# A change to a kernel

A Trainium2 kernel in raw Bass. Each change is traced through the code before it is run; then its result is given, and at the end why.

## The inputs

From the reference program:

~~~python
kernel_name = 'mk_xattn_ffn_d1_seqx_r4_1ec210'
~~~

The reference program's inputs, by name, type and shape:

~~~text
x: float32 [4, 512, 512]
ctx_512: float32 [4, 1601, 128]
L0_xattn_Wq: float32 [2048, 512]
L0_xattn_w_kc_q: float32 [16, 128, 384]
L0_xattn_w_kc_kv: float32 [16, 128, 128]
L0_xattn_W_qr: float32 [16, 384, 64]
L0_xattn_W_kr: float32 [16, 128, 64]
L0_xattn_Wo: float32 [512, 2048]
L0_ffn_router_w: float32 [512, 8]
L0_ffn_router_b: float32 [8]
L0_ffn_expert_w: float32 [8, 512, 512]
L0_ffn_expert_b: float32 [8, 512]
L0_ffn_proj_w: float32 [512, 512]
L0_ffn_proj_b: float32 [512]
L0_ffn_norm_w: float32 [512]
~~~

## The kernel

This version passes the check below. Parts that the changes do not touch are left out, as marked.

~~~python
from contextlib import ExitStack
import numpy as np
import concourse.bass as bass
from concourse import mybir
F32 = mybir.dt.float32
F32R = mybir.dt.float32r
U32 = mybir.dt.uint32
ACT = mybir.ActivationFunctionType
ALU = mybir.AluOpType
AX = mybir.AxisListType
P = 128
B, S, D = 4, 512, 512
L, C = 1601, 128
H, K, CQ, R = 16, 128, 384, 64
E = 8
LT = (L + P - 1) // P
LR = L - (LT - 1) * P
ST = S // P
KD = D // P
QT = CQ // P
CH = 402
CHUNKS = [(c * CH, min(CH, L + 1 - c * CH), min(CH, L - c * CH)) for c in range(4)]
GROUPS = [range(4 * g, min(4 * g + 4, LT)) for g in range(4)]
HW = S // 2
# ... lines 25 to 45 stand in the diff
    with eng.Fori(1, H // 2) as i:
        for p in (0, 1):
            step(i, p, i * 2 + p, False)
def build(nc, x, kv, w_first, w_fold, w_score, router_w, router_b, expert_w, expert_b, proj_w,
          proj_b, norm_w, rope_q, rope_k, iota, out):
    with ExitStack() as ctx:
        sem = lambda name: ctx.enter_context(nc.semaphore(name))
        x1_dram = nc.dram_tensor("x1_scratch", (P, NT, D), F32).ap()
        fold_g = nc.dram_tensor("g_scratch", (H, P, CQ), F32).ap()
        fold_o = nc.dram_tensor("wo_scratch", (H, P, D), F32).ap()
        folds_stored = sem("folds_stored")
        x1_stored = sem("x1_stored")
        with ExitStack() as mem:
            fold_weights(nc, mem, sem, w_fold, w_score, fold_g, fold_o, folds_stored)
        with ExitStack() as mem:
            attention(nc, mem, sem, x, kv, w_first, fold_g, fold_o, rope_q, rope_k, folds_stored,
# ... lines 62 to 65 left out
def fold_weights(nc, mem, sem, w_fold, w_score, fold_g, fold_o, folds_stored):
    sb = lambda name, shape, dt=F32: mem.enter_context(nc.sbuf_tensor(name, shape, dt))
# ... lines 68 to 70 left out
    bank = [mem.enter_context(nc.psum_tensor(f"fold_ps{i}", [P, 512], F32)) for i in range(4)]
    loaded, made_g, made_o = [sem("fold_loaded0"), sem("fold_loaded1")], sem("made_g"), sem("made_o")
    copied_g, copied_o = sem("copied_g"), sem("copied_o")
    with nc.Block() as block:
        @block.sync
        def _(sp):
            def step(i, p, n, first):
                if p == 0 and not first:
                    sp.wait_ge(made_o, i * 2)
                sp.dma_start(fold_in[p][:], w_fold[bass.ds(n, 1)].rearrange("a p n -> (a p) n")).then_inc(loaded[p], 16)
                sp.dma_start(score_in[p][:], w_score[bass.ds(n, 1)].rearrange("a p n -> (a p) n")).then_inc(loaded[p], 16)
# ... lines 82 to 97 left out
        def _(dve):
            def step(i, p, n, first):
                dve.wait_ge(made_g, n + 1)
                if p == 0 and not first:
                    dve.wait_ge(folds_stored, i * 64)
                nc.vector.tensor_copy(fold_out[p][:, 0:CQ], bank[2 * p][:, 0:CQ]).then_inc(copied_g, 1)
            pairs(dve, step)
        @block.scalar
        def _(act):
            def step(i, p, n, first):
                act.wait_ge(made_o, n + 1)
                if p == 0 and not first:
                    act.wait_ge(folds_stored, i * 64)
                nc.scalar.activation(fold_out[p][:, CQ:CQ + D], bank[2 * p + 1][:], ACT.Copy).then_inc(copied_o, 1)
                act.wait_ge(copied_o, n + 1)
                act.wait_ge(copied_g, n + 1)
                act.dma_start(fold_g[bass.ds(n, 1)].rearrange("a p n -> (a p) n"), fold_out[p][:, 0:CQ]).then_inc(folds_stored, 16)
                act.dma_start(fold_o[bass.ds(n, 1)].rearrange("a p n -> (a p) n"), fold_out[p][:, CQ:CQ + D]).then_inc(folds_stored, 16)
            pairs(act, step)
def attention(nc, mem, sem, x, kv, w_first, fold_g, fold_o, rope_q, rope_k, folds_stored, x1_dram,
              x1_stored):
    sb = lambda name, shape, dt=F32: mem.enter_context(nc.sbuf_tensor(name, shape, dt))
# ... lines 120 to 127 stand in the diff
    qc = [pair(f"qc{p}", [P, S]) for p in (0, 1)]
    ctxT = pair("ctxT", [P, S])
# ... lines 130 to 138 stand in the diff
    turned_q = sb("turned_q", [P, QT, S])
    ident = sb("ident", [P, P])
    mx = sb("mx", [P, 4])
    nmax = sb("nmax", [P, 2, ST])
    sums = sb("sums", [P, 2, ST, 4])
    rsum = sb("rsum", [P, 1])
    recip = sb("recip", [P, 2, ST])
    stats = sb("stats", [P, ST, 6])
    mv = sb("mv", [P, ST, 2])
    var = sb("var", [P, ST])
    std = sb("std", [P, ST])
# ... lines 150 to 156 stand in the diff
    score_bank = psum("score_bank", [P, 4, 512])
# ... lines 158 to 171 stand in the diff
    pv_done, ctx_hi, ctx_lo = sem("pv_done"), sem("ctx_hi"), sem("ctx_lo")
    qa_ready, qa_hi, qa_lo = sem("qa_ready"), sem("qa_hi"), sem("qa_lo")
    qb_ready, rope_mult, rope_sum = sem("qb_ready"), sem("rope_mult"), sem("rope_sum")
    rope_hi, rope_lo = sem("rope_hi"), sem("rope_lo")
    qc_ready, qc_hi, qc_lo = sem("qc_ready"), sem("qc_hi"), sem("qc_lo")
    op_ready, op_done = sem("op_ready"), sem("op_done")
    f32 = lambda ap: ap.bitcast(F32)
# ... lines 179 to 225 stand in the diff
            def low(out, full, high):
                return nc.gpsimd.tensor_tensor(out, full, f32(high), ALU.subtract)
# ... lines 228 to 233 stand in the diff
            def rope_low(n, m):
                pool.wait_ge(rope_hi, n * 3 + (m + 1))
                low(qr[1][:, m, :], straight[:, m, :], qr[0][:, m, :]).then_inc(rope_lo, 1)
# ... lines 237 to 261 stand in the diff
                nc.tensor.matmul(out, w[0], xx[0], start=first, stop=False)
                nc.tensor.matmul(out, w[0], xx[1], start=False, stop=False)
                return nc.tensor.matmul(out, w[1], xx[0], start=False, stop=last)
            def chain_a(n, part):
                if part[0] == 0:
                    pe.wait_ge(wq_lo, n + 1)
                for k in part:
                    w = [t[:, k * P:(k + 1) * P] for t in wq]
                    mm = split_product(item_bank[:], w, [t[:, k, :] for t in xnT], k == 0, k == KD - 1)
                if part[-1] == KD - 1:
# ... lines 272 to 288 stand in the diff
                lo, width, _ = CHUNKS[c]
                if t == 0 and c == 0:
                    pe.wait_ge(qc_lo, at.n + 1)
# ... lines 292 to 294 left out
                split_product(score_bank[:, c, 0:width], q, [k[:, lo:lo + width] for k in kvT], True, True).then_inc(scores_ready, 1)
            def turn(n, h, t, g, added=None):
# ... lines 297 to 299 left out
                if not (h == 0 and t == 0 and g < 2):
                    pe.wait_ge(e_lo, n * 16 + (4 * t + g - 1))
                if added is not None:
                    pe.wait_ge(op_done, added)
# ... lines 304 to 307 left out
            def context(n, half, part, first=False):
                out = ctx_bank[:, half * HW:(half + 1) * HW]
                if part == 0:
                    pe.wait_ge(e_lo, n * 16 + (8 * half + 8))
# ... lines 312 to 314 left out
                for lt in range(LT):
                    rows = min(P, L - lt * P)
                    mm = nc.tensor.matmul(out, kvl[kp][0:rows, lt, :], eT[half][ep][0:rows, lt, :],
                                          start=(part == 0 and lt == 0), stop=(part == 2 and lt == LT - 1))
                if part == 2:
                    mm.then_inc(pv_done, 1)
            def project(at, j):
                n = at.n - 1
                if j == 0:
# ... lines 324 to 335 stand in the diff
                    for c in range(4):
# ... lines 337 to 345 stand in the diff
                        if at.has(1):
                            chain_a(n + 1, range(0, KD))
                    if t == 1:
                        if at.has(1):
                            chain_b(n + 1, 0)
                        if at.has(-1):
                            context(n - 1, 1, 0)
# ... lines 353 to 398 stand in the diff
                return nc.scalar.activation(out, in_, ACT.Copy)
            def chain_hi(n, m):
                act.wait_ge(rope_sum, n * 3 + (m + 1))
                hi(qr[0][:, m, :], straight[:, m, :]).then_inc(rope_hi, 1)
            def turn_hi(n, h, t, g):
                act.wait_ge(e_turned, n * 16 + (4 * t + g + 1))
                half, k = t // 2, len(GROUPS[g])
                rows = P if g < 3 else LR
# ... lines 407 to 412 stand in the diff
                hi(ctxT[0][:, cols], ctx_bank[:, cols]).then_inc(ctx_hi, 1)
# ... lines 414 to 419 stand in the diff
                        if t == 0 and at.has(-1):
# ... lines 421 to 431 stand in the diff
                    if at.has(0):
                        act.wait_ge(nmax_ready, n * 4 + (t + 1))
                        for c, (lo, _, width) in enumerate(CHUNKS):
                            nc.scalar.activation(e32[t % 2][:, lo:lo + width], score_bank[:, c, 0:width], ACT.Exp,
                                                 bias=nmax[:, at.p, t:t + 1],
                                                 accum_out=sums[:, at.p, t, c:c + 1]).then_inc(exp_done, 1)
# ... lines 438 to 479 stand in the diff
                return nc.vector.tensor_tensor(out, full, f32(high), ALU.subtract)
            def chain_rope(n, m, first=False):
                dve.wait_ge(qb_ready, n * 3 + (m + 1))
                if m == 0 and not first:
                    dve.wait_ge(rope_lo, n * 3)
                nc.vector.tensor_tensor(straight[:, m, :], item_bank[:], cos_q[:, m, :], ALU.mult)
                if m < 2:
                    nc.vector.tensor_tensor(turned_q[:, 1 - m, :], item_bank[:], sin_q[:, m, :], ALU.mult).then_inc(rope_mult, 1)
                else:
                    nc.vector.tensor_tensor(turned_q[64:P, m, :], item_bank[0:64, :], sin_q[0:64, m, :], ALU.mult)
                    nc.vector.tensor_tensor(turned_q[0:64, m, :], item_bank[64:P, :], sin_q[64:P, m, :], ALU.mult).then_inc(rope_mult, 1)
            def turn_lo(n, t, g):
# ... lines 492 to 495 left out
                low(eT[half][1][0:rows, 4 * g:4 * g + k, cols], turn_bank[g % 2][0:rows, 0:k, :],
                    eT[half][0][0:rows, 4 * g:4 * g + k, cols]).then_inc(e_lo, 1)
            def reciprocal(n, p, t):
                dve.wait_ge(exp_done, n * 16 + (4 * t + 4))
                nc.vector.tensor_reduce(rsum[:], sums[:, p, t, :], AX.X, ALU.add).then_inc(sum_done, 1)
                dve.wait_ge(sum_done, n * 4 + (t + 1))
                nc.vector.reciprocal(recip[:, p, t:t + 1], rsum[:]).then_inc(recip_done, 1)
            def context_lo(n, half):
                dve.wait_ge(ctx_hi, n * 2 + (half + 1))
                cols = slice(half * HW, (half + 1) * HW)
                low(ctxT[1][:, cols], ctx_bank[:, cols], ctxT[0][:, cols]).then_inc(ctx_lo, 1)
            def add_output(n, p, j, first):
                dve.wait_ge(op_ready, n * 4 + (j + 1))
# ... lines 509 to 519 stand in the diff
                            nc.vector.tensor_reduce(mx[:, c:c + 1], score_bank[:, c, 0:width], AX.X, ALU.max).then_inc(max_part, 1)
                        if t > 0 and at.has(0):
                            turn_lo(n, t - 1, c)
# ... lines 523 to 526 left out
                        nc.vector.tensor_reduce(nmax[:, at.p, t:t + 1], mx[:], AX.X, ALU.max, negate=True).then_inc(nmax_ready, 1)
                    if t > 0 and at.has(0):
# ... lines 529 to 550 stand in the diff
                            low(qc[1 - at.p][1][:], item_bank[:], qc[1 - at.p][0][:]).then_inc(qc_lo, 1)
# ... lines 552 to 607 stand in the diff
    pair = lambda name, shape: (sb(name + "_hi", shape, F32R), sb(name + "_lo", shape, F32R))
    ew = pair("ew", [P, E * KD, D])
    pw = pair("pw", [P, KD, D])
# ... lines 611 to 615 left out
    rw_in, lane, ident = sb("rw_in", [P, KD, E]), sb("lane", [P, E]), sb("ident2", [P, P])
# ... lines 617 to 622 left out
    stats, mv, var, std, rstd = col(0, 6), col(6, 2), col(8), col(9), col(10)
# ... lines 624 to 706 left out
            def turn(bank, src, done):
                for k in range(KD):
                    mm = nc.tensor.transpose(bank[:, k, :], src[:, k * P:(k + 1) * P], ident[:])
                mm.then_inc(done, 1)
# ... lines 711 to 748 left out
            def hi(out_ap, in_):
                return nc.scalar.activation(out_ap, in_, ACT.Copy)
# ... lines 751 to 793 left out
            def low(out_ap, full, high):
                return nc.vector.tensor_tensor(out_ap, full, f32(high), ALU.subtract)
# ... lines 796 to 814 left out
                def step(i, ins):
                    ins.then_inc(s["route_step"], 1)
                    dve.wait_ge(s["route_step"], n * 9 + (i + 1))
# ... lines 818 to 827 left out
                def step(i, ins):
                    ins.then_inc(s["route_step"], 1)
                    dve.wait_ge(s["route_step"], n * 9 + (i + 1))
# ... lines 831 to 901 left out
    return np.repeat(np.sin(f), 2, axis=-1), np.repeat(np.cos(f), 2, axis=-1)
def _layout(inputs):
    a = {k: np.asarray(v) for k, v in inputs.items()}
    order = np.r_[0:128, 192:320, 128:192, 320:384]
    wq = a["L0_xattn_Wq"].reshape(H, K, KD, P).transpose(0, 3, 2, 1).reshape(H, P, D)
    w_first = np.concatenate([wq, a["L0_xattn_w_kc_q"][:, :, order]], axis=2)
    wo = a["L0_xattn_Wo"].reshape(D, H, K).transpose(1, 2, 0)
# ... lines 909 to 911 left out
    sin, cos = _rope(S, CQ)
    pack = lambda t: t.T.reshape(QT, P, S).transpose(1, 0, 2)
    partner = np.r_[192:320, 0:128, 320:384, 128:192]
# ... lines 915 to 923 stand in the diff
    iota = np.broadcast_to(np.arange(E, dtype=np.float32), (P, E))
    return {"x": a["x"], "kv": a["ctx_512"], "w_first": w_first, "w_fold": w_fold, "w_score": w_score,
# ... lines 926 to 938 left out
~~~

## The check

Each version is built for the chip and then run in the instruction-level simulator with its race detector on. The run must end, and the outputs must be finite and agree with the reference within bounds. A version can fail by a data race, a semaphore race, a deadlock, NaN or inf, wrong values, a read of memory that it has not written, or a refusal by the build. The simulator fills memory that was never written with NaN and refuses most reads of bytes that still belong to an earlier tile. The race detector takes semaphore waits and drains, with what follows from them, as order. Queue order serves between TensorE's matmuls and transposes, except in the row-tile case below; on another engine it does not order a compute instruction's write after an earlier compute instruction's read, whatever the distance. It also counts as data races, when nothing orders them, two engines on one PSUM bank and 32-partition quadrant, reads included; two matmuls from different row tiles of one tiling mode into one bank and quadrant; and two Pool instructions in which different Q7 cores both read or both write the same 16 partitions, the cores being counted from each operand's start partition. A wait on an engine's compute instruction covers its earlier compute instructions. Most reads of SBUF or PSUM bytes last written under another tensor's name are refused, padding included.

## Change 1, to the kernel above

~~~diff
--- before.py
+++ after.py
@@ -25,21 +25,27 @@
 NT = B * ST
 LN_EPS, RMS_EPS = 1e-5, 1e-6
 WQ = D + CQ
+OUT_STAGE = (2, 2, 3, 3)
 AK = 2
 class Place:
-    def __init__(self, h, n, p):
-        self.h, self.n, self.p = h, n, p
+    def __init__(self, h, n, p, stored=None, next_batch=None):
+        self.h, self.n, self.p, self.stored, self.next_batch = h, n, p, stored, next_batch
     def has(self, d):
         return self.h is None or 0 <= self.h + d < H
-def heads_of(eng, b, step):
+def heads_of(eng, b, step, first=True, last=True):
     n0 = b * H
     for h in (0, 1):
-        step(Place(h, n0 + h, h % 2))
+        step(Place(h, n0 + h, h % 2, stored=None if first else b))
     with eng.Fori(1, H // 2 - 1) as i:
         for p in (0, 1):
             step(Place(None, n0 + i * 2 + p, p))
     for h in range(H - 2, H + 1):
-        step(Place(h, n0 + h, h % 2))
+        step(Place(h, n0 + h, h % 2, next_batch=None if last else b + 1))
+def batches(eng, step):
+    step(0, True, False)
+    with eng.Fori(1, B - 1) as b:
+        step(b, False, False)
+    step(B - 1, False, True)
 def pairs(eng, step):
     for p in (0, 1):
         step(0, p, p, True)
@@ -120,8 +126,11 @@
     pair = lambda name, shape: (sb(name + "_hi", shape, F32R), sb(name + "_lo", shape, F32R))
     kvT = pair("kvT", [P, LT * P])
     kvl = pair("kvl", [P, LT, C])
+    with ExitStack() as shared:
+        kv_in = shared.enter_context(nc.sbuf_tensor("kv_in", [P, LT, C], F32))
     xnT = pair("xnT", [P, KD, S])
-    wq = pair("wq", [P, WQ + CQ])
+    wq = pair("wq", [P, D])
+    wr = pair("wr", [P, 2 * CQ])
     wo = pair("wo", [P, D])
     qk = pair("qk", [P, S])
     qr = pair("qr", [P, QT, S])
@@ -130,9 +139,11 @@
     e32 = [sb(f"e32_{p}", [P, L + 1]) for p in (0, 1)]
     x1 = sb("x1", [P, ST, D])
     xn = [sb(f"xn{p}", [P, D]) for p in (0, 1)]
-    kv_in = sb("kv_in", [P, LT, C])
-    wq_in = sb("wq_in", [P, WQ + CQ])
+    wq_in = sb("wq_in", [P, D])
+    wr_in = sb("wr_in", [P, 2 * CQ])
     wo_in = sb("wo_in", [P, D])
+    x_next = sb("x_next", [P, ST, D])
+    trig_k = sb("trig_k", [P, 2, LT, C // 2])
     cos_q = sb("cos_q", [P, QT, S])
     sin_q = sb("sin_q", [P, QT, S])
     straight = sb("straight", [P, QT, S])
@@ -150,7 +161,6 @@
     rstd = sb("rstd", [P, ST])
     with ExitStack() as shared:
         sh = lambda name, shape: shared.enter_context(nc.sbuf_tensor(name, shape, F32))
-        cos_k, sin_k = sh("cos_k", [P, LT, C]), sh("sin_k", [P, LT, C])
         kv_r, kv_t = sh("kv_r", [P, LT, C]), sh("kv_t", [P, LT, C])
     eT = [pair(f"eT{f}", [P, LT, HW]) for f in (0, 1)]
     psum = lambda name, shape: mem.enter_context(nc.psum_tensor(name, shape, F32))
@@ -158,14 +168,16 @@
     turn_bank = [psum(f"turn_bank{i}", [P, 4, P]) for i in (0, 1)]
     ctx_bank = psum("ctx_bank", [P, S])
     item_bank = psum("item_bank", [P, 512])
-    tables_in, kv_loaded, krope_in, x_in = sem("tables_in"), sem("kv_loaded"), sem("krope_in"), sem("x_in")
-    wq_loaded, wo_loaded = sem("wq_loaded"), sem("wo_loaded")
+    tables_in, kv_loaded, x_in = sem("tables_in"), sem("kv_loaded"), sem("x_in")
+    rotary_in = sem("rotary_in")
+    wq_loaded, wr_loaded, wo_loaded = sem("wq_loaded"), sem("wr_loaded"), sem("wo_loaded")
     ident_zero, ident_ready, pad_ready = sem("ident_zero"), sem("ident_ready"), sem("pad_ready")
     stat_made, var_ready, eps_added, std_ready, rstd_ready, xn_ready = (sem("stat_made"), sem("var_ready"),
         sem("eps_added"), sem("std_ready"), sem("rstd_ready"), sem("xn_ready"))
     kv_mult, kv_roped, kv_hi, kv_lo = sem("kv_mult"), sem("kv_roped"), sem("kv_hi"), sem("kv_lo")
     pro_turned, pro_hi, pro_lo = sem("pro_turned"), sem("pro_hi"), sem("pro_lo")
     wq_hi, wq_lo, wo_hi, wo_lo = sem("wq_hi"), sem("wq_lo"), sem("wo_hi"), sem("wo_lo")
+    wr_hi, wr_lo = sem("wr_hi"), sem("wr_lo")
     scores_ready, max_part, nmax_ready = sem("scores_ready"), sem("max_part"), sem("nmax_ready")
     exp_done, sum_done, recip_done = sem("exp_done"), sem("sum_done"), sem("recip_done")
     e_turned, e_hi, e_lo = sem("e_turned"), sem("e_hi"), sem("e_lo")
@@ -179,47 +191,57 @@
     with nc.Block() as block:
         @block.sync
         def _(sp):
-            sp.dma_start(cos_q[:], rope_q[0]).then_inc(tables_in, 16)
-            sp.dma_start(sin_q[:], rope_q[1]).then_inc(tables_in, 16)
-            sp.wait_ge(pad_ready, 1)
-            sp.wait_ge(folds_stored, 32 * H)
             one = lambda t, h: t[bass.ds(h, 1)].rearrange("a p n -> (a p) n")
-            def load_batch(b, first):
+            def load_inputs(b, first):
+                if not first:
+                    sp.wait_ge(op_done, b * 64 - 60)
+                sp.dma_start(x_next[:], x[bass.ds(b, 1)].rearrange("a (t p) d -> p (a t) d", p=P)).then_inc(x_in, 16)
+                if first:
+                    sp.dma_start(trig_k[:], rope_k).then_inc(rotary_in, 16)
+                sp.wait_ge(pad_ready, b + 1)
                 kv_b = kv[bass.ds(b, 1)]
-                if not first:
-                    sp.wait_ge(kv_mult, b * 3)
                 sp.dma_start(kv_in[:, 0:LT - 1, :], kv_b[:, 0:(LT - 1) * P].rearrange("a (t p) c -> p (a t) c", p=P)).then_inc(kv_loaded, 16)
                 sp.dma_start(kv_in[0:LR, LT - 1, :], kv_b[:, (LT - 1) * P:L].rearrange("a p c -> (a p) c")).then_inc(kv_loaded, 16)
-                if not first:
-                    sp.wait_ge(pv_done, b * 2 * H)
-                sp.dma_start(cos_k[:], rope_k[0]).then_inc(krope_in, 16)
-                sp.dma_start(sin_k[:], rope_k[1]).then_inc(krope_in, 16)
-                if not first:
-                    sp.wait_ge(x1_stored, b * 16)
-                sp.dma_start(x1[:], x[bass.ds(b, 1)].rearrange("a (t p) d -> p (a t) d", p=P)).then_inc(x_in, 16)
-                def load_first(h, free):
+            def load_weights(b, first, last):
+                def load_query(h, free):
                     if free is not None:
                         sp.wait_ge(wq_lo, free)
-                    sp.dma_start(wq_in[:, 0:WQ], one(w_first, h)).then_inc(wq_loaded, 16)
-                    sp.dma_start(wq_in[:, WQ:WQ + CQ], one(fold_g, h)).then_inc(wq_loaded, 16)
+                    sp.dma_start(wq_in[:], one(w_first, h)[:, 0:D]).then_inc(wq_loaded, 16)
+                def load_rotary(h, free):
+                    if free is not None:
+                        sp.wait_ge(wr_lo, free)
+                    sp.dma_start(wr_in[:, 0:CQ], one(w_first, h)[:, D:WQ]).then_inc(wr_loaded, 16)
+                    sp.dma_start(wr_in[:, CQ:2 * CQ], one(fold_g, h)).then_inc(wr_loaded, 16)
                 def load_out(h, free):
                     if free is not None:
                         sp.wait_ge(wo_lo, free)
                     sp.dma_start(wo_in[:], one(fold_o, h)).then_inc(wo_loaded, 16)
-                load_first(0, None if first else b * H)
-                load_first(1, b * H + 1)
-                load_out(0, None if first else b * H)
-                with sp.Fori(2, H) as h:
-                    load_first(h, b * H + h)
-                    load_out(h - 1, b * H + h - 1)
-                load_out(H - 1, b * H + H - 1)
-            load_batch(0, True)
-            with sp.Fori(1, B) as b:
-                load_batch(b, False)
+                n0 = b * H
+                load_query(0, None if first else n0)
+                load_rotary(0, None if first else n0)
+                load_query(1, n0 + 1)
+                load_rotary(1, n0 + 1)
+                load_query(2, n0 + 2)
+                load_rotary(2, n0 + 2)
+                load_query(3, n0 + 3)
+                load_out(0, None if first else n0)
+                with sp.Fori(2, H - 2) as h:
+                    load_rotary(h + 1, n0 + h + 1)
+                    load_query(h + 2, n0 + h + 2)
+                    load_out(h - 1, n0 + h - 1)
+                load_rotary(H - 1, n0 + H - 1)
+                if not last:
+                    load_inputs(b + 1, False)
+                for h in range(H - 3, H):
+                    load_out(h, n0 + h)
+            load_inputs(0, True)
+            sp.dma_start(cos_q[:], rope_q[0]).then_inc(tables_in, 16)
+            sp.dma_start(sin_q[:], rope_q[1]).then_inc(tables_in, 16)
+            sp.wait_ge(folds_stored, 32 * H)
+            batches(sp, load_weights)
         @block.gpsimd
         def _(pool):
             nc.gpsimd.memset(ident[:], 0.0).then_inc(ident_zero, 1)
-            nc.gpsimd.memset(kv_in[:, LT - 1, :], 0.0).then_inc(pad_ready, 1)
             pool.wait_ge(ident_zero, 1)
             nc.gpsimd.affine_select(out=ident[:], in_=ident[:], compare_op=ALU.not_equal, fill=1.0, base=0,
                                     pattern=[[-1, P]], channel_multiplier=1).then_inc(ident_ready, 1)
@@ -228,6 +250,9 @@
             def first_low(n):
                 pool.wait_ge(wq_hi, n + 1)
                 low(wq[1][:], wq_in[:], wq[0][:]).then_inc(wq_lo, 1)
+            def rotary_low(n):
+                pool.wait_ge(wr_hi, n + 1)
+                low(wr[1][:], wr_in[:], wr[0][:]).then_inc(wr_lo, 1)
             def rope(n, m):
                 pool.wait_ge(rope_mult, n * 3 + max(2, m + 1))
                 nc.gpsimd.tensor_tensor(straight[:, m, :], straight[:, m, :], turned_q[:, m, :], ALU.add).then_inc(rope_sum, 1)
@@ -237,25 +262,26 @@
             def head(at):
                 n = at.n
                 if at.has(1):
+                    rotary_low(n + 1)
+                if at.has(-1):
+                    pool.wait_ge(wo_hi, n)
+                    low(wo[1][:], wo_in[:], wo[0][:]).then_inc(wo_lo, 1)
+                if at.has(2):
+                    first_low(n + 2)
+                if at.has(1):
                     rope(n + 1, 0)
                     rope(n + 1, 1)
                     rope_low(n + 1, 0)
                     rope_low(n + 1, 1)
                     rope(n + 1, 2)
                     rope_low(n + 1, 2)
-                if at.has(2):
-                    first_low(n + 2)
-                if at.has(0):
-                    pool.wait_ge(wo_hi, n + 1)
-                    low(wo[1][:], wo_in[:], wo[0][:]).then_inc(wo_lo, 1)
-            with pool.Fori(0, B) as b:
+            def batch(b, first, last):
                 n0 = b * H
                 first_low(n0)
-                for m in range(QT):
-                    rope(n0, m)
-                    rope_low(n0, m)
+                rotary_low(n0)
                 first_low(n0 + 1)
                 heads_of(pool, b, head)
+            batches(pool, batch)
         @block.tensor
         def _(pe):
             def split_product(out, w, xx, first, last):
@@ -272,17 +298,18 @@
                     mm.then_inc(qa_ready, 1)
             def chain_b(n, m):
                 if m == 0:
+                    pe.wait_ge(wr_lo, n + 1)
                     pe.wait_ge(qa_lo, n + 1)
                 else:
                     pe.wait_ge(rope_mult, n * 3 + m)
-                w = [t[:, D + m * P:D + (m + 1) * P] for t in wq]
+                w = [t[:, m * P:(m + 1) * P] for t in wr]
                 split_product(item_bank[:], w, [t[:] for t in qk], True, True).then_inc(qb_ready, 1)
             def chain_c(n):
                 pe.wait_ge(rope_mult, n * 3 + 3)
                 for m in range(QT):
                     if m != 1:
                         pe.wait_ge(rope_lo, n * 3 + max(2, m + 1))
-                    w = [t[:, WQ + m * P:WQ + (m + 1) * P] for t in wq]
+                    w = [t[:, CQ + m * P:CQ + (m + 1) * P] for t in wr]
                     mm = split_product(item_bank[:], w, [t[:, m, :] for t in qr], m == 0, m == QT - 1)
                 mm.then_inc(qc_ready, 1)
             def scores(at, t, c):
@@ -324,12 +351,16 @@
                     pe.wait_ge(wo_lo, n + 1)
                 if j % 2 == 0:
                     pe.wait_ge(ctx_lo, n * 2 + (j // 2 + 1))
-                if at.has(0):
-                    pe.wait_ge(e_lo, at.n * 16 + ((j + 7) if j < 2 else (j + 9)))
+                if at.has(0) or OUT_STAGE[j] == 0:
+                    pe.wait_ge(e_lo, at.n * 16 + (4 * OUT_STAGE[j] - 1 + j % 2))
                 elif j >= 2:
                     pe.wait_ge(op_done, n * 4 + (j - 1))
                 out = turn_bank[j % 2][:].rearrange("p k c -> p (k c)")
                 split_product(out, [t[:, j * P:(j + 1) * P] for t in ctxT], [t[:] for t in wo], True, True).then_inc(op_ready, 1)
+            def outputs_before(n, t, bank, any_before):
+                before, heads = (t - 1, 1) if t > 0 else (ST - 1, 2)
+                those = [j for j in range(ST) if OUT_STAGE[j] == before and j % 2 == bank]
+                return n * 4 + (those[-1] + 1 - heads * 4) if those and any_before else None
             def head(at):
                 n = at.n
                 for t in range(ST):
@@ -337,9 +368,9 @@
                         if at.has(0):
                             scores(at, t, c)
                         if t > 0 and at.has(0):
-                            turn(n, at.h, t - 1, c, n * 4 + (c - 3) if t == 3 and c < 2 and at.has(-1) else None)
+                            turn(n, at.h, t - 1, c, outputs_before(n, t, c, at.has(-1)))
                         if t == 0 and at.has(-1):
-                            turn(n - 1, None, ST - 1, c, n * 4 + (c - 5) if c < 2 and at.has(-2) else None)
+                            turn(n - 1, None, ST - 1, c, outputs_before(n, 0, c, at.has(-2)))
                     if t == 0:
                         if at.has(-1):
                             context(n - 1, 0, 2)
@@ -353,46 +384,54 @@
                             context(n - 1, 1, 1)
                         if at.has(1):
                             chain_b(n + 1, 1)
-                    if t == 2:
                         if at.has(-1):
                             context(n - 1, 1, 2)
+                    if t == 2:
+                        if at.has(1):
+                            chain_b(n + 1, 2)
+                        if at.has(-1):
                             project(at, 0)
                             project(at, 1)
-                        if at.has(1):
-                            chain_b(n + 1, 2)
+                        if at.has(0):
+                            context(n, 0, 0, at.h == 0)
                     if t == 3:
                         if at.has(1):
                             chain_c(n + 1)
-                        if at.has(0):
-                            context(n, 0, 0, at.h == 0)
                         if at.has(-1):
                             project(at, 2)
                             project(at, 3)
                         if at.has(0):
                             context(n, 0, 1)
-            pe.wait_ge(ident_ready, 1)
-            with pe.Fori(0, B) as b:
-                for g in range(8):
-                    if g >= 2:
-                        pe.wait_ge(pro_lo, b * 8 + (g - 1))
-                    if g < 4:
-                        pe.wait_ge(xn_ready, b * 4 + (g + 1))
-                        for k in range(KD):
-                            mm = nc.tensor.transpose(turn_bank[g % 2][:, k, :], xn[g % 2][:, k * P:(k + 1) * P], ident[:])
-                    else:
-                        if g == 4:
-                            pe.wait_ge(kv_roped, b + 1)
-                        for i, lt in enumerate(GROUPS[g - 4]):
-                            mm = nc.tensor.transpose(turn_bank[g % 2][:, i, :], kv_r[:, lt, :], ident[:])
-                    mm.then_inc(pro_turned, 1)
+            def turn_inputs(b, first, g):
+                if g >= 2:
+                    pe.wait_ge(pro_lo, b * 8 + (g - 1))
+                elif not first:
+                    pe.wait_ge(op_done, b * 64 + (g - 1))
+                if g < 4:
+                    pe.wait_ge(xn_ready, b * 4 + (g + 1))
+                    for k in range(KD):
+                        mm = nc.tensor.transpose(turn_bank[g % 2][:, k, :], xn[g % 2][:, k * P:(k + 1) * P], ident[:])
+                else:
+                    if g == 4:
+                        pe.wait_ge(kv_roped, b * 2 + 2)
+                    for i, lt in enumerate(GROUPS[g - 4]):
+                        mm = nc.tensor.transpose(turn_bank[g % 2][:, i, :], kv_r[:, lt, :], ident[:])
+                mm.then_inc(pro_turned, 1)
+            def batch(b, first, last):
                 n0 = b * H
-                pe.wait_ge(pro_lo, b * 8 + 8)
+                for g in range(4):
+                    turn_inputs(b, first, g)
+                pe.wait_ge(pro_lo, b * 8 + 4)
                 chain_a(n0, range(KD))
+                turn_inputs(b, first, 4)
                 for m in range(QT):
                     chain_b(n0, m)
+                    turn_inputs(b, first, m + 5)
                 chain_c(n0)
-                pe.wait_ge(kv_lo, b + 1)
+                pe.wait_ge(pro_lo, b * 8 + 8)
                 heads_of(pe, b, head)
+            pe.wait_ge(ident_ready, 1)
+            batches(pe, batch)
         @block.scalar
         def _(act):
             def hi(out, in_):
@@ -407,6 +446,16 @@
                 if g == 0 and t % 2 == 0 and h != 0:
                     act.wait_ge(pv_done, n * 2 + (half - 1))
                 hi(eT[half][0][0:rows, 4 * g:4 * g + k, (t % 2) * P:(t % 2 + 1) * P], turn_bank[g % 2][0:rows, 0:k, :]).then_inc(e_hi, 1)
+            def query_weights_hi(n, first=False):
+                act.wait_ge(wq_loaded, n * 16 + 16)
+                if not first:
+                    act.wait_ge(qa_ready, n)
+                hi(wq[0][:], wq_in[:]).then_inc(wq_hi, 1)
+            def rotary_weights_hi(n, first=False):
+                act.wait_ge(wr_loaded, n * 32 + 32)
+                if not first:
+                    act.wait_ge(qc_ready, n)
+                hi(wr[0][:], wr_in[:]).then_inc(wr_hi, 1)
             def context_hi(n, half):
                 act.wait_ge(pv_done, n * 2 + (half + 1))
                 cols = slice(half * HW, (half + 1) * HW)
@@ -414,6 +463,8 @@
             def head(at):
                 n = at.n
                 for t in range(ST):
+                    if t == 2 and at.has(-1):
+                        context_hi(n - 1, 1)
                     for g in range(4):
                         if t > 0 and at.has(0):
                             turn_hi(n, at.h, t - 1, g)
@@ -421,11 +472,15 @@
                             turn_hi(n - 1, None, ST - 1, g)
                         if t == 3 and g == 1 and at.has(1):
                             chain_hi(n + 1, 2)
+                        if t == 0 and g == 1 and at.has(1):
+                            rotary_weights_hi(n + 1)
                     if t == 2 and at.has(1):
                         chain_hi(n + 1, 0)
                         chain_hi(n + 1, 1)
                     if t == 0 and at.has(-1):
                         context_hi(n - 1, 0)
+                    if t == 0 and at.h == H and at.next_batch is not None:
+                        norm_root(at.next_batch)
                     if t == 3 and at.has(1):
                         act.wait_ge(qc_ready, n + 2)
                         hi(qc[1 - at.p][0][:], item_bank[:]).then_inc(qc_hi, 1)
@@ -438,42 +493,53 @@
                     if t == 0 and at.has(1):
                         act.wait_ge(qa_ready, n + 2)
                         hi(qk[0][:], item_bank[:]).then_inc(qa_hi, 1)
-                    if t == 2 and at.has(-1):
-                        context_hi(n - 1, 1)
-                    if t == 3 and at.has(2):
-                        act.wait_ge(wq_loaded, n * 32 + 96)
-                        hi(wq[0][:], wq_in[:]).then_inc(wq_hi, 1)
-                    if t == 3 and at.has(0):
-                        act.wait_ge(wo_loaded, n * 16 + 16)
-                        if at.has(-1):
-                            act.wait_ge(op_ready, n * 4)
+                    if t == 1 and at.has(-1):
+                        act.wait_ge(wo_loaded, n * 16)
+                        if at.has(-2):
+                            act.wait_ge(op_ready, n * 4 - 4)
                         hi(wo[0][:], wo_in[:]).then_inc(wo_hi, 1)
-            with act.Fori(0, B) as b:
-                n0 = b * H
+                    if t == 1 and at.has(2):
+                        query_weights_hi(n + 2)
+            def norm_root(b):
                 act.wait_ge(eps_added, b + 1)
                 nc.scalar.activation(std[:], var[:], ACT.Sqrt).then_inc(std_ready, 1)
-                act.wait_ge(wq_loaded, n0 * 32 + 32)
-                hi(wq[0][:], wq_in[:]).then_inc(wq_hi, 1)
-                for g in range(8):
-                    act.wait_ge(pro_turned, b * 8 + (g + 1))
-                    if g < 4:
-                        hi(xnT[0][:, :, g * P:(g + 1) * P], turn_bank[g % 2][:]).then_inc(pro_hi, 1)
-                    else:
-                        k = len(GROUPS[g - 4])
-                        lo = GROUPS[g - 4][0] * P
-                        hi(kvT[0][:, lo:lo + k * P], turn_bank[g % 2][:, 0:k, :].rearrange("p k c -> p (k c)")).then_inc(pro_hi, 1)
-                hi(kvl[0][:], kv_r[:]).then_inc(kv_hi, 1)
+            def inputs_hi(b, g):
+                act.wait_ge(pro_turned, b * 8 + (g + 1))
+                if g < 4:
+                    hi(xnT[0][:, :, g * P:(g + 1) * P], turn_bank[g % 2][:]).then_inc(pro_hi, 1)
+                else:
+                    k = len(GROUPS[g - 4])
+                    lo = GROUPS[g - 4][0] * P
+                    hi(kvT[0][:, lo:lo + k * P], turn_bank[g % 2][:, 0:k, :].rearrange("p k c -> p (k c)")).then_inc(pro_hi, 1)
+            def batch(b, first, last):
+                n0 = b * H
+                query_weights_hi(n0, first)
+                rotary_weights_hi(n0, first)
+                if not first:
+                    act.wait_ge(op_done, n0 * 4)
+                    act.dma_start(x1_dram[:, bass.ds(b * ST - ST, ST), :], x1[:]).then_inc(x1_stored, 16)
+                act.wait_ge(kv_mult, b * 3 + 3)
+                for g in range(4):
+                    inputs_hi(b, g)
                 act.wait_ge(qa_ready, n0 + 1)
                 hi(qk[0][:], item_bank[:]).then_inc(qa_hi, 1)
-                for m in range(QT):
-                    chain_hi(n0, m)
+                query_weights_hi(n0 + 1)
+                inputs_hi(b, 4)
+                inputs_hi(b, 5)
+                chain_hi(n0, 0)
+                chain_hi(n0, 1)
+                inputs_hi(b, 6)
+                inputs_hi(b, 7)
+                chain_hi(n0, 2)
+                hi(kvl[0][:], kv_r[:]).then_inc(kv_hi, 1)
                 act.wait_ge(qc_ready, n0 + 1)
                 hi(qc[0][0][:], item_bank[:]).then_inc(qc_hi, 1)
-                act.wait_ge(wq_loaded, n0 * 32 + 64)
-                hi(wq[0][:], wq_in[:]).then_inc(wq_hi, 1)
-                heads_of(act, b, head)
-                act.wait_ge(op_done, n0 * 4 + 4 * H)
-                act.dma_start(x1_dram[:, bass.ds(b * ST, ST), :], x1[:]).then_inc(x1_stored, 16)
+                act.wait_ge(kv_lo, b + 1)
+                heads_of(act, b, head, first, last)
+            norm_root(0)
+            batches(act, batch)
+            act.wait_ge(op_done, B * H * 4)
+            act.dma_start(x1_dram[:, B * ST - ST:B * ST, :], x1[:]).then_inc(x1_stored, 16)
         @block.vector
         def _(dve):
             def low(out, full, high):
@@ -509,11 +575,48 @@
                 if not first:
                     dve.wait_ge(op_done, n * 4 + (j - 3))
                 out = turn_bank[j % 2][:].rearrange("p k c -> p (k c)")
-                nc.vector.scalar_tensor_tensor(x1[:, j, :], out, recip[:, p, j:j + 1], x1[:, j, :],
+                so_far = x_next if first else x1
+                nc.vector.scalar_tensor_tensor(x1[:, j, :], out, recip[:, p, j:j + 1], so_far[:, j, :],
                                                ALU.mult, ALU.add).then_inc(op_done, 1)
+            def norm_stats(b):
+                dve.wait_ge(x_in, b * 16 + 16)
+                for t in range(ST):
+                    nc.vector.bn_stats(stats[:, t, :], x_next[:, t, :]).then_inc(stat_made, 1)
+                dve.wait_ge(stat_made, b * 4 + 4)
+                nc.vector.memset(rsum[:], 0.0)
+                for t in range(ST):
+                    nc.vector.bn_aggr(mv[:, t, :], stats[:, t, :]).then_inc(var_ready, 1)
+                dve.wait_ge(var_ready, b * 4 + 4)
+                nc.vector.tensor_scalar(var[:], mv[:, :, 1], LN_EPS, None, ALU.add).then_inc(eps_added, 1)
+            def norm(b, t):
+                if t == 0:
+                    dve.wait_ge(std_ready, b + 1)
+                    nc.vector.reciprocal(rstd[:], std[:]).then_inc(rstd_ready, 1)
+                    dve.wait_ge(rstd_ready, b + 1)
+                if t >= 2:
+                    dve.wait_ge(pro_turned, b * 8 + (t - 1))
+                nc.vector.tensor_scalar(xn[t % 2][:], x_next[:, t, :], mv[:, t, 0:1], rstd[:, t:t + 1],
+                                        ALU.subtract, ALU.mult).then_inc(xn_ready, 1)
+            two = lambda ap: ap.rearrange("p t (f two) -> p t f two", two=2)
+            hc, fc = C // 2, C // 4
+            def trig(which, lo, hi):
+                return trig_k[:, which, :, lo:hi].rearrange("p t (f o) -> p t f o", o=1).broadcast_to([P, LT, hi - lo, 2])
+            def rope_keys_products(b, first):
+                dve.wait_ge(kv_loaded, b * 32 + 32)
+                if not first:
+                    dve.wait_ge(pv_done, b * 2 * H - 1)
+                nc.vector.tensor_tensor(two(kv_t[:, :, 0:hc]), two(kv_in[:, :, hc:C]), trig(1, 0, fc), ALU.mult).then_inc(kv_mult, 1)
+                nc.vector.tensor_tensor(two(kv_t[:, :, hc:C]), two(kv_in[:, :, 0:hc]), trig(1, fc, hc), ALU.mult).then_inc(kv_mult, 1)
+                nc.vector.tensor_tensor(two(kv_r[:]), two(kv_in[:]), trig(0, 0, hc), ALU.mult).then_inc(kv_mult, 1)
+            def rope_keys_sums(b):
+                dve.wait_ge(kv_mult, b * 3 + 3)
+                nc.vector.tensor_tensor(kv_r[:, :, 0:hc], kv_r[:, :, 0:hc], kv_t[:, :, 0:hc], ALU.subtract).then_inc(kv_roped, 1)
+                nc.vector.tensor_tensor(kv_r[:, :, hc:C], kv_r[:, :, hc:C], kv_t[:, :, hc:C], ALU.add).then_inc(kv_roped, 1)
             def head(at):
                 n = at.n
                 for t in range(ST):
+                    if t == 2 and at.has(-1):
+                        context_lo(n - 1, 1)
                     for c, (_, _, width) in enumerate(CHUNKS):
                         if at.has(0):
                             dve.wait_ge(scores_ready, n * 16 + (4 * t + c + 1))
@@ -529,22 +632,28 @@
                         reciprocal(n, at.p, t - 1)
                     if t == 0 and at.has(-1):
                         reciprocal(n - 1, 1 - at.p, ST - 1)
-                    if t == 0 and at.has(-1):
-                        context_lo(n - 1, 0)
-                    if t == 0 and at.has(1):
-                        dve.wait_ge(qa_hi, n + 2)
-                        low(qk[1][:], item_bank[:], qk[0][:]).then_inc(qa_lo, 1)
-                    if t == 1 and at.has(1):
-                        chain_rope(n + 1, 0)
-                        chain_rope(n + 1, 1)
-                    if t == 2 and at.has(-1):
-                        add_output(n - 1, 1 - at.p, 0, at.h == 1)
-                        add_output(n - 1, 1 - at.p, 1, at.h == 1)
+                    if t == 0:
+                        if at.has(-1):
+                            context_lo(n - 1, 0)
+                        if at.has(1):
+                            dve.wait_ge(qa_hi, n + 2)
+                            low(qk[1][:], item_bank[:], qk[0][:]).then_inc(qa_lo, 1)
+                    if t == 1:
+                        if at.has(1):
+                            chain_rope(n + 1, 0)
+                            chain_rope(n + 1, 1)
                     if t == 2:
                         if at.has(1):
                             chain_rope(n + 1, 2)
                         if at.has(-1):
-                            context_lo(n - 1, 1)
+                            if at.h == 1 and at.stored is not None:
+                                dve.wait_ge(x1_stored, at.stored * 16)
+                            add_output(n - 1, 1 - at.p, 0, at.h == 1)
+                            add_output(n - 1, 1 - at.p, 1, at.h == 1)
+                    if t == 0 and at.h == H and at.next_batch is not None:
+                        norm(at.next_batch, 0)
+                        norm(at.next_batch, 1)
+                        rope_keys_products(at.next_batch, False)
                     if t == 3:
                         if at.has(1):
                             dve.wait_ge(qc_hi, n + 2)
@@ -552,56 +661,67 @@
                         if at.has(-1):
                             add_output(n - 1, 1 - at.p, 2, at.h == 1)
                             add_output(n - 1, 1 - at.p, 3, at.h == 1)
-            dve.wait_ge(tables_in, 32)
-            with dve.Fori(0, B) as b:
+                    if t == 0 and at.h == H - 1 and at.next_batch is not None:
+                        dve.wait_ge(qa_ready, n + 1)
+                        pad_keys()
+                    if t == 3 and at.h == H - 1 and at.next_batch is not None:
+                        norm_stats(at.next_batch)
+                    if t == 3 and at.h == H and at.next_batch is not None:
+                        rope_keys_sums(at.next_batch)
+            def pad_keys():
+                nc.vector.tensor_tensor(kv_in[:, LT - 1, :], ident[:], ident[:], ALU.subtract).then_inc(pad_ready, 1)
+            def inputs_low(b, g):
+                dve.wait_ge(pro_hi, b * 8 + (g + 1))
+                if g < 4:
+                    low(xnT[1][:, :, g * P:(g + 1) * P], turn_bank[g % 2][:], xnT[0][:, :, g * P:(g + 1) * P]).then_inc(pro_lo, 1)
+                else:
+                    k = len(GROUPS[g - 4])
+                    lo = GROUPS[g - 4][0] * P
+                    low(kvT[1][:, lo:lo + k * P], turn_bank[g % 2][:, 0:k, :].rearrange("p k c -> p (k c)"),
+                        kvT[0][:, lo:lo + k * P]).then_inc(pro_lo, 1)
+            def first_rope(n, m):
+                dve.wait_ge(rope_mult, n * 3 + max(2, m + 1))
+                nc.vector.tensor_tensor(straight[:, m, :], straight[:, m, :], turned_q[:, m, :], ALU.add).then_inc(rope_sum, 1)
+            def first_rope_low(n, m):
+                dve.wait_ge(rope_hi, n * 3 + (m + 1))
+                low(qr[1][:, m, :], straight[:, m, :], qr[0][:, m, :]).then_inc(rope_lo, 1)
+            def batch(b, first, last):
                 n0 = b * H
-                dve.wait_ge(x_in, b * 16 + 16)
-                for t in range(ST):
-                    nc.vector.bn_stats(stats[:, t, :], x1[:, t, :]).then_inc(stat_made, 1)
-                dve.wait_ge(stat_made, b * 4 + 4)
-                nc.vector.memset(rsum[:], 0.0)
-                for t in range(ST):
-                    nc.vector.bn_aggr(mv[:, t, :], stats[:, t, :]).then_inc(var_ready, 1)
-                dve.wait_ge(var_ready, b * 4 + 4)
-                nc.vector.tensor_scalar(var[:], mv[:, :, 1], LN_EPS, None, ALU.add).then_inc(eps_added, 1)
-                dve.wait_ge(std_ready, b + 1)
-                nc.vector.reciprocal(rstd[:], std[:]).then_inc(rstd_ready, 1)
-                dve.wait_ge(rstd_ready, b + 1)
-                def norm(t):
-                    if t >= 2:
-                        dve.wait_ge(pro_turned, b * 8 + (t - 1))
-                    nc.vector.tensor_scalar(xn[t % 2][:], x1[:, t, :], mv[:, t, 0:1], rstd[:, t:t + 1],
-                                            ALU.subtract, ALU.mult).then_inc(xn_ready, 1)
-                norm(0)
-                norm(1)
-                dve.wait_ge(kv_loaded, b * 32 + 32)
-                dve.wait_ge(krope_in, b * 32 + 32)
-                hc = C // 2
-                nc.vector.tensor_tensor(kv_t[:, :, 0:hc], kv_in[:, :, hc:C], sin_k[:, :, 0:hc], ALU.mult).then_inc(kv_mult, 1)
-                nc.vector.tensor_tensor(kv_t[:, :, hc:C], kv_in[:, :, 0:hc], sin_k[:, :, hc:C], ALU.mult).then_inc(kv_mult, 1)
-                nc.vector.tensor_tensor(kv_r[:], kv_in[:], cos_k[:], ALU.mult).then_inc(kv_mult, 1)
-                dve.wait_ge(kv_mult, b * 3 + 3)
-                nc.vector.tensor_tensor(kv_r[:], kv_r[:], kv_t[:], ALU.add).then_inc(kv_roped, 1)
-                for g in range(8):
-                    dve.wait_ge(pro_hi, b * 8 + (g + 1))
-                    if g < 4:
-                        low(xnT[1][:, :, g * P:(g + 1) * P], turn_bank[g % 2][:], xnT[0][:, :, g * P:(g + 1) * P]).then_inc(pro_lo, 1)
-                        if g < 2:
-                            norm(g + 2)
-                    else:
-                        k = len(GROUPS[g - 4])
-                        lo = GROUPS[g - 4][0] * P
-                        low(kvT[1][:, lo:lo + k * P], turn_bank[g % 2][:, 0:k, :].rearrange("p k c -> p (k c)"),
-                            kvT[0][:, lo:lo + k * P]).then_inc(pro_lo, 1)
+                for g in range(4):
+                    inputs_low(b, g)
+                    if g < 2:
+                        norm(b, g + 2)
+                if first:
+                    dve.wait_ge(tables_in, 32)
+                dve.wait_ge(qa_hi, n0 + 1)
+                low(qk[1][:], item_bank[:], qk[0][:]).then_inc(qa_lo, 1)
+                inputs_low(b, 4)
+                chain_rope(n0, 0, True)
+                inputs_low(b, 5)
+                chain_rope(n0, 1, True)
+                first_rope(n0, 0)
+                first_rope(n0, 1)
+                inputs_low(b, 6)
+                first_rope_low(n0, 0)
+                chain_rope(n0, 2, True)
+                first_rope(n0, 2)
+                first_rope_low(n0, 1)
+                inputs_low(b, 7)
+                first_rope_low(n0, 2)
+                dve.wait_ge(qc_hi, n0 + 1)
+                low(qc[0][1][:], item_bank[:], qc[0][0][:]).then_inc(qc_lo, 1)
                 dve.wait_ge(kv_hi, b + 1)
                 low(kvl[1][:], kv_r[:], kvl[0][:]).then_inc(kv_lo, 1)
-                dve.wait_ge(qa_hi, n0 + 1)
-                low(qk[1][:], item_bank[:], qk[0][:]).then_inc(qa_lo, 1)
-                for m in range(QT):
-                    chain_rope(n0, m, True)
-                dve.wait_ge(qc_hi, n0 + 1)
-                low(qc[0][1][:], item_bank[:], qc[0][0][:]).then_inc(qc_lo, 1)
-                heads_of(dve, b, head)
+                heads_of(dve, b, head, first, last)
+            dve.wait_ge(ident_ready, 1)
+            pad_keys()
+            norm_stats(0)
+            norm(0, 0)
+            norm(0, 1)
+            dve.wait_ge(rotary_in, 16)
+            rope_keys_products(0, True)
+            rope_keys_sums(0)
+            batches(dve, batch)
 def experts(nc, mem, sem, x1_dram, x1_stored, router_w, router_b, expert_w, expert_b, proj_w, proj_b,
             norm_w, iota, out):
     sb = lambda name, shape, dt=F32: mem.enter_context(nc.sbuf_tensor(name, shape, dt))
@@ -915,9 +1035,8 @@
     sign = np.r_[np.ones(128), -np.ones(128), np.ones(64), -np.ones(64)].astype(np.float32)
     rope_q = np.stack([pack(cos[:, order]), pack(sin[:, partner] * sign)])
     sin, cos = _rope(L, C)
-    sin = sin * np.r_[-np.ones(C // 2), np.ones(C // 2)].astype(np.float32)
-    pad = lambda t: np.concatenate([t, np.zeros((LT * P - L, C), np.float32)]).reshape(LT, P, C).transpose(1, 0, 2)
-    rope_k = np.stack([pad(cos), pad(sin)])
+    pad = lambda t: np.concatenate([t, np.zeros((LT * P - L, C // 2), np.float32)]).reshape(LT, P, C // 2).transpose(1, 0, 2)
+    rope_k = np.stack([pad(cos[:, ::2]), pad(sin[:, ::2])], axis=1)
     ew = a["L0_ffn_expert_w"].reshape(E, KD, P, D).transpose(0, 2, 1, 3)
     pw = a["L0_ffn_proj_w"].reshape(KD, P, D).transpose(1, 0, 2)
     rw = a["L0_ffn_router_w"].reshape(KD, P, E).transpose(1, 0, 2)
~~~

### Trace

1. Hunks in order.
 - Helpers: `OUT_STAGE`, `Place.stored/next_batch`, `batches` (batch 0 unrolled, a `Fori(1, B - 1)`, then batch B-1).
 - SBUF: `kv_in` allocated in a stack that closes at once; `wq` split into `wq` and `wr`; new `x_next`, `trig_k`; `cos_k`, `sin_k` gone.
 - Semaphores: `rotary_in`, `wr_loaded`, `wr_hi`, `wr_lo` added, `krope_in` removed.
 - SP: `load_inputs`, `load_weights`; next batch's inputs are fetched inside this batch's weight stream.
 - Pool: `rotary_low`; the `wo` low moves to `at.has(-1)`; the pad memset is removed.
 - PE: `wr` operands, `outputs_before`, `turn_inputs` interleaved with head 0's chains.
 - ACT: `wo` copy moved to t == 1 of the next head; x1 store moved to the next batch's start.
 - DVE: norm, key rotation and `pad_keys` moved to the batch tail.
 - Host: half-width cos and sin tables.

2. Space, in bytes per partition. `kvT`, `kvl` 26624; `xnT` 16384 (43008); `wq` 4096, `wr` 6144, `wo` 4096, `qk` 4096 (61440); `qr` 12288, `qc` 8192, `ctxT` 4096 (86016); `e32` 12816 (98832); `x1` 8192, `xn` 4096 (111120); `wq_in` 2048, `wr_in` 3072, `wo_in` 2048 (118288); `x_next` 8192, `trig_k` 6656 (133136); four tables 24576 (157712); `ident` 512; small tensors 388 (158612); `eT` 53248: 211860. With rounding to 32 bytes about 212000. The Trainium skill's SBUF page gives about 208 KiB usable, 212992. It fits narrowly.

3. Does the alias of `kv_in` with `xnT_hi` clash? `kv_in` is 6656 bytes at 26624, inside `xnT_hi` (8192). ACT does `act.wait_ge(kv_mult, b * 3 + 3)` before any `inputs_hi`, so the three products have read `kv_in`. For the next batch `pad_keys` follows `dve.wait_ge(qa_ready, n + 1)` at h = 15, value n0 + 16, after the last `chain_a`. The DMA waits `pad_ready`. The pad covers all 128 partitions of tile 12, then 65 rows are loaded over it. Closed.

4. Do `kv_r` and `kv_t` (13312 bytes together, now exactly `eT0_hi`) clash with the last head? `pv_done` gains 2 per head, half 0 first. The wait `b * 2 * H - 1` for b = 1 is 31: half 0 of head 15 is done, and only half 0 reads `eT[0]`. In the new batch ACT waits `kv_lo` b + 1 before `heads_of`, covering DVE's last read of `kv_r`. Closed.

5. `x1` and `x_next`. The reload of `x_next` waits `op_done` b*64 - 60, for b = 1 the value 4: the four first-head adds that read it are done. The first write of `x1` in batch 1 waits `x1_stored` 16, incremented by the store that ACT issues at batch 1's start after `op_done` 64. Ordered.

6. PSUM turn banks. `turn_inputs` g = 0 waits 64b - 1 (output 2, bank 0) and g = 1 waits 64b (output 3, bank 1). `outputs_before` at t = 3, c = 0 gives n*4 - 3, output 0 of head n - 1; at t = 0, c = 0 gives n*4 - 5, output 2 of head n - 2. Both match the bank's last reader.

7. New operands. The rotations use DVE `tensor_tensor` with all inputs in SBUF from partition 0, views [128, 13, 32 or 64, 2], with a repeated read for `trig`. `trig_k` is fully loaded, with padded zeros, and `rotary_in` 16 is waited. `pad_keys` reads `ident` after `ident_ready`. Legal and written.

8. SP's stream in batch 0, by hand (n0 = 0). Prefix: query 0, rotary 0, query 1, rotary 1, query 2, rotary 2, query 3, `load_out(0)`. Loop `sp.Fori(2, H - 2)`, h = 2..13 (the old `Fori(2, H)` with `load_out(h - 1)` and a trailing `load_out(H - 1)` shows the end is exclusive): rotary 3..14, query 4..15, `load_out` 1..12. Then `load_rotary(15)`, then `load_inputs(1, False)`, and only then `load_out` 13, 14, 15. So 13 loads of `wo_in`, `wo_loaded` = 208, precede `load_inputs`.

9. Can `load_inputs(1)` proceed before head 14 needs its `wo`? Its first wait is `op_done` 4, long met. The next is `sp.wait_ge(pad_ready, b + 1)` = 2. The increments are one from the initial `pad_keys()`, and one per batch under `if t == 0 and at.h == H - 1 and at.next_batch is not None`, so DVE must finish the t = 0 work of head 15.

10. What does ACT need at head 14? At t = 1: `act.wait_ge(wo_loaded, n * 16)` with n = 14, value 224. That is load 14, `load_out(13)`. SP holds it behind the wait of step 9. Only `load_out` increments `wo_loaded`, so ACT stops at 208 against 224.

11. Could DVE still reach head 15 with ACT stopped there? ACT's t = 1 `turn_hi` calls and exponentials precede the wait, so DVE finishes t = 1 of head 14. At t = 2 DVE runs `turn_lo(n, 1, c)`, the low part eT - hi, which needs ACT's `turn_hi(n, h, 1, g)` output and its `e_hi`. Its wait lines are left out, but DVE also needs `scores_ready` and `nmax` work at t = 3: the score banks of t = 2 are drained by ACT's exponentials at t = 2, and `reciprocal(n, p, 2)` waits `exp_done` n*16 + 12, which ACT has not made. That printed wait alone stops DVE at t = 3 of head 14; also `context_lo(n - 1, 1)` at t = 2 waits `ctx_hi`, issued by ACT at its t = 2. DVE never arrives at head 15.

12. Is there another way out? PE's `project` needs `wo_lo`, and Pool's low waits `wo_hi` 14, so both stop too. The cycle is SP (`pad_ready` 2) → DVE (`ctx_hi`) → ACT (`wo_loaded` 224) → SP. A middle trip closes: at head 8 ACT needs 128, meaning `load_out` 0..7, and SP's trip h = 8 supplies `load_out(7)` after rotary 9 and query 10, whose frees come from heads 7 and 8 earlier in ACT and Pool order. Only the batch tail is cut.

13. Weighing: aliases, PSUM banks and x1 hand-offs are ordered, and space fits by about 1 KB. The wait cycle arises in batch 0 at head 14 on every schedule, because SP executes its waits in program order. The forecast is a hang before any output exists.

Verdict before the run: it deadlocks (chance of passing: 3 in 100).

### Result

The version deadlocked.

~~~text
DeadlockException: Deadlock detected!
simulate(): machine quiescent with 48 timeline(s) still parked — deadlock:
  core 0 I-10002: parked on SemWait { wait: SyncWait { sync_type: semaphore, id: 147, ant_name: Some("ctx_hi"), wait_mode: sem_ge_imm, wait_value: Some(28), wait_reg: None }, receive_overhead_ns: 7 }
  core 0 I-2399: parked on SemWait { wait: SyncWait { sync_type: semaphore, id: 145, ant_name: Some("e_lo"), wait_mode: sem_ge_imm, wait_value: Some(229), wait_reg: None }, receive_overhead_ns: 29 }
[cut]
~~~

## Trying a fix

Steps 8 to 12 found this. `ctx_hi` 28 is DVE's `context_lo(13, 1)` in head 14; `e_lo` 229 is PE's turn t = 1, g = 2 there. A repair must issue `load_out` 13 and 14 before SP waits for `pad_ready`; issuing all three outputs first keeps their loop whole.

~~~diff
--- before.py
+++ after.py
@@ -231,8 +231,8 @@
                     load_out(h - 1, n0 + h - 1)
                 load_rotary(H - 1, n0 + H - 1)
+                for h in range(H - 3, H):
+                    load_out(h, n0 + h)
                 if not last:
                     load_inputs(b + 1, False)
-                for h in range(H - 3, H):
-                    load_out(h, n0 + h)
             load_inputs(0, True)
             sp.dma_start(cos_q[:], rope_q[0]).then_inc(tables_in, 16)
~~~

`load_out(15)` needs `wo_lo` n0 + 15, which Pool gives in head 15 after ACT's t = 1, and nothing there needs the next inputs. DVE pads at t = 0 of that head and first waits for `x_in` at t = 3, so no cycle remains. Load counts and space are unchanged. The risk is a race at the batch hand-over, which the hang hid; the aliases and PSUM waits recount as ordered, though some lines are left out. Chance of passing: 84 in 100.

The patched version passed the check.

The pass confirms the cause; it was not run on a chip. The patch cures the fault, as the order of SP's loads was the error. "A repair must issue `load_out` 13 and 14" is false: `load_out(13)` alone lets DVE reach `pad_keys()` in head 15. The patch gives up fetching `x_next` before `load_out(15)`'s wait on `wo_lo`; `load_inputs` could also stand just before that load.

## Why change 1 failed

The rule: an engine runs its queue in program order, so a load behind a wait cannot serve the work that meets the wait. SP's queue broke it by placing the next batch's inputs ahead of the last output loads. Before the change, `load_out(H - 1, b * H + H - 1)` ended each batch's loads and the next `load_batch` came after it.

A chip would hang too (not run): the Trainium skill's page on debugging hangs names unsatisfiable semaphore waits as a cause.

The trace in hindsight. The forecast was right, by the true cause. Steps 8 to 11 decided it.

Step 12 has one false detail: the frees for rotary 9 and query 10 "come from heads 7 and 8". `wr_lo` 9 comes from `rotary_low(n + 1)` and `wq_lo` 10 from `first_low(n + 2)`, both in head 7. The middle trip still closes.

Step 11 notes that `turn_lo`'s waits are left out, but rests on printed ones. The pass of the patched version shows that the build accepts the space total of step 2 and that the simulator raises no objection to the aliases of steps 3 and 4.

To carry over. When a prefetch for the next batch is placed inside a queue of current loads, check that no load needed to satisfy the prefetch's wait stands behind that wait on the same queue.
